# A change to a kernel

A Trainium2 kernel in Tile. Each change is traced through the code before it is run; then its result is given, and at the end why.

## The kernel

This version passes the check below.

~~~python
from contextlib import ExitStack
import concourse.bass as bass
import concourse.tile as tile
from concourse import mybir
from concourse.bass import ts
from concourse.masks import make_identity
from concourse._compat import with_exitstack
F32 = mybir.dt.float32
BF16 = mybir.dt.bfloat16
U16 = mybir.dt.uint16
I32 = mybir.dt.int32
AF = mybir.ActivationFunctionType
ALU = mybir.AluOpType
AX = mybir.AxisListType
PSUM = bass.MemoryType.PSUM
DRAM = bass.MemoryType.DRAM
P = 128
BIG = 3.0e38
LORA_SCALE = 32.0 / 64.0
MIX_SCALE = 32.0 / 16.0
def quantizer_tables(nc, work, const, psum, cb):
    K = cb.shape[1]
    T = K - 1
    levels = K.bit_length() - 1
    assert K == 1 << levels
    top = work.tile([P, 1], F32, name="top")
    nc.vector.tensor_reduce(top, cb, AX.X, ALU.max, apply_absolute_value=True)
    nc.vector.tensor_scalar(top, top, 1e-8, None, ALU.max)
    rtop = work.tile([P, 1], F32, name="rtop")
    nc.vector.reciprocal(rtop, top)
    nc.vector.tensor_scalar(cb, cb, rtop, None, ALU.mult)
    t = work.tile([P, T], F32, name="t")
    nc.vector.tensor_tensor(t, cb[:, 0:T], cb[:, 1:K], ALU.add)
    nc.vector.tensor_scalar(t, t, 0.5, None, ALU.mult)
    lo = work.tile([P, 1], F32, name="lo0")
    hi = work.tile([P, 1], F32, name="hi0")
    nc.vector.memset(lo, -BIG)
    nc.vector.memset(hi, BIG)
    for d in range(levels):
        n = 1 << d
        first, apart = (K >> (d + 1)) - 1, K >> d
        node = t[:, first : first + (n - 1) * apart + 1 : apart]
        lo2 = work.tile([P, n, 2], F32, name=f"lo{d + 1}")
        hi2 = work.tile([P, n, 2], F32, name=f"hi{d + 1}")
        nc.vector.tensor_copy(lo2[:, :, 0], lo)
        nc.vector.tensor_tensor(lo2[:, :, 1], lo, node, ALU.max)
        nc.vector.tensor_tensor(hi2[:, :, 0], hi, node, ALU.min)
        nc.vector.tensor_copy(hi2[:, :, 1], hi)
        lo, hi = (a.rearrange("p n c -> p (n c)") for a in (lo2, hi2))
    before = work.tile([P, T, T], F32, name="before")
    nc.gpsimd.memset(before, 0.0)
    for m in range(1, T):
        nc.gpsimd.memset(before[:, m, 0:m], 1.0)
    place = work.tile([P, T], F32, name="place")
    nc.vector.tensor_reduce(place, before, AX.X, ALU.add)
    def inner(a, n):
        return a.unsqueeze(1).to_broadcast([P, n, a.shape[1]])
    def outer(a, n):
        return a.unsqueeze(2).to_broadcast([P, a.shape[1], n])
    less = work.tile([P, T, T], F32, name="less")
    nc.vector.tensor_tensor(less, inner(t, T), outer(t, T), ALU.is_equal)
    nc.vector.tensor_tensor(before, before, less, ALU.mult)
    nc.vector.tensor_tensor(less, inner(t, T), outer(t, T), ALU.is_lt)
    nc.vector.tensor_tensor(less, less, before, ALU.add)
    rank = work.tile([P, T], F32, name="rank")
    nc.vector.tensor_reduce(rank, less, AX.X, ALU.add)
    nc.vector.tensor_tensor(less, inner(rank, T), outer(place, T), ALU.is_equal)
    nc.vector.tensor_tensor(less, less, inner(t, T), ALU.mult)
    tsort = work.tile([P, T], F32, name="tsort")
    nc.vector.tensor_reduce(tsort, less, AX.X, ALU.add)
    leaf = work.tile([P, T, K], F32, name="leaf")
    below = work.tile([P, T, K], F32, name="below")
    nc.vector.tensor_tensor(leaf, outer(tsort, K), inner(lo, T), ALU.is_ge)
    nc.vector.tensor_tensor(below, outer(tsort, K), inner(hi, T), ALU.is_lt)
    nc.vector.tensor_tensor(leaf, leaf, below, ALU.mult)
    nc.vector.tensor_tensor(leaf, leaf, inner(cb, T), ALU.mult)
    step = psum.tile([P, T], F32, name="step")
    nc.vector.tensor_reduce(step, leaf, AX.X, ALU.add)
    neg_t = const.tile([P, T], F32, name="neg_t")
    nc.vector.tensor_scalar(neg_t, tsort, -1.0, 0.0, ALU.mult, ALU.add)
    return neg_t, step
def exp_exact(nc, work, out, x):
    shape = list(x.shape)
    v = nc.vector
    v.tensor_scalar(x, x, -87.0, 88.0, ALU.max, ALU.min)
    k = work.tile(shape, F32, name="exp_k")
    half = 1.5 * 2.0**23
    v.tensor_scalar(k, x, 1.44269504088896341, half, ALU.mult, ALU.add)
    v.tensor_scalar(k, k, half, None, ALU.subtract)
    r = work.tile(shape, F32, name="exp_r")
    v.scalar_tensor_tensor(r, k, -0.693359375, x, ALU.mult, ALU.add)
    v.scalar_tensor_tensor(r, k, 2.12194440e-4, r, ALU.mult, ALU.add)
    y = work.tile(shape, F32, name="exp_y")
    v.tensor_scalar(y, r, 1.9875691500e-4, None, ALU.mult)
    for c in (1.3981999507e-3, 8.3334519073e-3, 4.1665795894e-2, 1.6666665459e-1, 5.0000001201e-1):
        v.scalar_tensor_tensor(y, y, c, r, ALU.add, ALU.mult)
    v.tensor_tensor(y, y, r, ALU.mult)
    v.tensor_tensor(y, y, r, ALU.add)
    bits = work.tile(shape, I32, name="exp_bits")
    v.tensor_scalar(bits, k, 127.0, float(1 << 23), ALU.add, ALU.mult)
    v.scalar_tensor_tensor(out, y, 1.0, bits.bitcast(F32), ALU.add, ALU.mult)
@with_exitstack
def adaln_ffn_kernel(
    ctx: ExitStack,
    tc: tile.TileContext,
    xT: bass.AP,
    codebook: bass.AP,
    weight: bass.AP,
    scale_log: bass.AP,
    lora_A: bass.AP,
    lora_B: bass.AP,
    lora_BT: bass.AP,
    wbT: bass.AP,
    bias: bass.AP,
    raT: bass.AP,
    bwT: bass.AP,
    cores: bass.AP,
    outT: bass.AP,
):
    nc = tc.nc
    D, N = xT.shape
    NS, _, NM, _ = weight.shape
    NB = wbT.shape[0]
    OQ = wbT.shape[3]
    O = NB * OQ
    BC = OQ // 4
    NOB = O // P
    NI = D // P
    R = lora_A.shape[0]
    NRA = raT.shape[2]
    Q = bwT.shape[0]
    E = NRA - Q
    K = codebook.shape[0]
    T = K - 1
    F = NM * P
    RP = 32
    TG = 1024
    HT = TG // 2
    QT = TG // 4
    NG = N // TG
    NSUB = TG // P
    OUTER = [1, 5, 6, 2, 3, 7, 4]
    INNER = [1, 6, 2, 5, 7, 3, 4]
    slot = {m: i for i, m in enumerate(OUTER)}
    place = {m: i for i, m in enumerate((1, 2, 4, 5, 6, 3, 7))}
    NK = NS // 4
    HB = NK * 2
    strip = [j * NK + k for k in range(NK) for j in range(4)]
    const = ctx.enter_context(tc.tile_pool(name="const", bufs=1))
    dram = ctx.enter_context(tc.tile_pool(name="dram", bufs=1, space=DRAM))
    rac = const.tile([P, NS, RP], F32, name="rac")
    nc.gpsimd.memset(rac, 0.0)
    cb = const.tile([P, K], F32, name="cb")
    ident = const.tile([P, P], F32, name="ident")
    ones = const.tile([P, 1], F32, name="ones")
    accs = [const.tile([P, HT], F32, name=f"accs_{h}") for h in range(2)]
    cores_sb = const.tile([P, 4, RP], F32, name="cores_sb")
    bw_sb = const.tile([P, NOB // 4, P], F32, name="bw_sb")
    def constants():
        make_identity(nc, ident)
        nc.gpsimd.memset(cores_sb, 0.0)
        nc.gpsimd.tensor_copy(ones, ident[:, Q : Q + 1])
        for j in range(1, 4):
            nc.gpsimd.tensor_tensor(ones, ones, ident[:, RP * j + Q : RP * j + Q + 1], ALU.add)
        for j in range(4):
            nc.sync.dma_start(cores_sb[:, j, 0:Q], cores)
            for rows, what in ((slice(RP * j, RP * j + Q), bwT), (slice(RP * j + Q, RP * j + Q + 1), bias)):
                nc.sync.dma_start(bw_sb[rows], what.rearrange("q (n j p) -> q j n p", j=4, p=P)[:, j])
    wc_dram = [dram.tile([P, 4, NB, 4, BC], F32, name=f"wc_dram{g}") for g in range(NK)]
    s_dram = dram.tile([7, 7, P, NK, OQ], F32, name="s_dram")
    UP = {1: 0, 2: 1, 7: 2, 4: 3}
    MORE = {5: 0, 6: 1, 3: 2}
    PAIRS = [(1, 2), (7, 4), (5, 6), (3,)]
    cols = {}
    def columns(g, b, up, more):
        cols[g, b] = {
            "up": up.rearrange("p (j b a c) -> p j b a c", j=4, b=2, a=2),
            "more": more.rearrange("p (j b a c) -> p j b a c", j=3, b=2, a=2),
        }
    def fetch(g, b):
        for j in range(4):
            ih, col = j // 2, j % 2
            nc.sync.dma_start(
                cols[g, b]["up"][:, ih::2, col],
                wc_dram[g][:, j, b].rearrange("p (h a) c -> p h a c", a=2),
            )
    def outer_w(v, g, b):
        up, more = cols[g, b]["up"], cols[g, b]["more"]
        def t(out, in0, in1, op):
            out, in0, in1 = (x.rearrange("p b a c -> p (b a c)") for x in (out, in0, in1))
            v.tensor_tensor(out, in0, in1, op)
        t(more[:, 0], up[:, 2], up[:, 3], ALU.add)
        t(more[:, 1], more[:, 0], up[:, 0], ALU.subtract)
        t(up[:, 2], up[:, 0], up[:, 2], ALU.subtract)
        t(more[:, 2], up[:, 1], more[:, 1], ALU.subtract)
    def inner_w(v, z, w11, w21, w12, w22):
        v.tensor_tensor(z[:, :, 0], w21, w22, ALU.add)
        v.tensor_tensor(z[:, :, 1], z[:, :, 0], w11, ALU.subtract)
        v.tensor_tensor(z[:, :, 3], w11, w21, ALU.subtract)
        v.tensor_tensor(z[:, :, 2], w12, z[:, :, 1], ALU.subtract)
    def some(g, b, ms):
        which, at = ("up", UP) if ms[0] in UP else ("more", MORE)
        return cols[g, b][which][:, at[ms[0]] : at[ms[0]] + len(ms)]
    def inner_some(v, g, b, ms, z):
        z = z.rearrange("p (o m c) -> p o m c", o=2, m=4)
        y = some(g, b, ms)
        inner_w(v, z[:, 0 : len(ms)], *(y[:, :, c, a] for c in range(2) for a in range(2)))
        cols[g, b][ms] = z
    def put(g, b, ms, q=nc.sync):
        c = ts(b, BC)
        y, z = some(g, b, ms), cols[g, b][ms]
        step = slot[ms[-1]] - slot[ms[0]] or 1
        to = s_dram[slot[ms[0]] : slot[ms[-1]] + 1 : step].rearrange("k m p g o -> p k m g o")
        for n in range(len(ms)):
            q.dma_start(to[:, n, 1:3, g, c], y[:, n, 1])
            q.dma_start(to[:, n, 3:7, g, c], z[:, n])
        q.dma_start(to[:, :, 0, g, c], y[:, :, 0, 0])
    with ExitStack() as sa:
        sa.enter_context(tc.manual_schedule())
        lap = sa.enter_context(tc.tile_pool(name="lap", bufs=4))
        big = sa.enter_context(tc.tile_pool(name="big", bufs=1))
        wcp = sa.enter_context(tc.tile_pool(name="wcp", bufs=3))
        wpool = sa.enter_context(tc.tile_pool(name="wpool", bufs=2))
        psum_t = sa.enter_context(tc.tile_pool(name="psum_t", bufs=1, space=PSUM))
        psum_d = sa.enter_context(tc.tile_pool(name="psum_d", bufs=1, space=PSUM))
        psum_m = sa.enter_context(tc.tile_pool(name="psum_m", bufs=3, space=PSUM))
        psum_a = sa.enter_context(tc.tile_pool(name="psum_a", bufs=2, space=PSUM))
        acc = [psum_a.tile([P, HT], F32, tag="acc", name=f"acc_{h}") for h in range(2)]
        ca = sa.enter_context(tc.tile_pool(name="ca", bufs=1))
        scale = ca.tile([P, NS, NM], F32, name="scale")
        rscale = ca.tile([P, NS, NM], F32, name="rscale")
        lora_BT_sb = ca.tile([2 * R, 2, 4, P], F32, name="lora_BT_sb")
        zp = sa.enter_context(tc.tile_pool(name="zp", bufs=2))
        strips = {}
        def load_w(i):
            w = wpool.tile([P, NM, P], F32, tag="w", name=f"w_{i}")
            nc.sync.dma_start(w, weight[strip[i]])
            strips.setdefault(i, {})["w"] = w
        def load_la(i):
            la = lap.tile([2 * R, P], F32, tag="la", name=f"la_{i}")
            for h in range(2):
                nc.sync.dma_start(la[h * R : h * R + R], lora_A[:, ts(strip[i], P)])
            strips.setdefault(i, {})["la"] = la
        with tc.tile_pool(name="tables", bufs=1) as tables:
            log = tables.tile([P, NS * NM], F32, name="log")
            nc.scalar.dma_start(log, scale_log.rearrange("p s m -> p (s m)"))
            for h in range(2):
                nc.scalar.dma_start(
                    lora_BT_sb[h * R : h * R + R], lora_BT.rearrange("r (f h n p) -> r h f n p", h=2, n=4, p=P)[:, h]
                )
            nc.sync.dma_start(cb, codebook.partition_broadcast(P))
            load_w(0)
            for i in range(3):
                load_la(i)
            load_w(1)
            exp_exact(nc, tables, scale.rearrange("p s m -> p (s m)"), log)
            nc.vector.reciprocal(rscale, scale)
            neg_t, step = quantizer_tables(nc, tables, const, psum_t, cb)
        mpool = sa.enter_context(tc.tile_pool(name="mpool", bufs=2))
        ypool = sa.enter_context(tc.tile_pool(name="ypool", bufs=1))
        apool = sa.enter_context(tc.tile_pool(name="apool", bufs=3))
        spool = sa.enter_context(tc.tile_pool(name="spool", bufs=2))
        xsp = sa.enter_context(tc.tile_pool(name="xsp", bufs=4))
        cl = sa.enter_context(tc.tile_pool(name="cl", bufs=1))
        lora_B_sb = zp.tile([P, NM, R], F32, tag="z", name="lora_B_sb")
        nc.sync.dma_start(lora_B_sb, lora_B.rearrange("(m p) r -> p m r", p=P))
        NST = NB // 2
        wb = []
        for b in range(NST):
            t = big.tile([P, NM, OQ], F32, name=f"wb_{b}")
            for h in range(2):
                m = ts(h, NM // 2)
                (nc.sync if h == 0 else nc.scalar).dma_start(t[:, m, :], wbT[b][:, m, :])
            wb.append(t)
        ra_sb = cl.tile([P, NM, NRA], F32, name="ra_sb")
        nc.sync.dma_start(ra_sb, raT)
        NC = 4
        CM = NM // NC
        stream = [(b, c) for c in range(NC) for b in range(NST, NB)]
        stream += [(b, c) for b in range(NST, NB) for c in range(NC)] * NS
        pieces = []
        def load_piece(q=nc.sync):
            if len(pieces) < len(stream):
                b, c = stream[len(pieces)]
                t = wcp.tile([P, CM, OQ], F32, tag="wbp", name=f"wbp_{len(pieces)}")
                q.dma_start(t, wbT[b][:, ts(c, CM), :])
                pieces.append(t)
        for _ in range(3):
            load_piece()
        taken = iter(range(len(stream)))
        def delta(i, f):
            d = psum_d.tile([P, NM // 2, P], F32, tag="d", name=f"d_{i}_{f}")
            for n in range(4):
                for h in range(2):
                    rows = slice(h * R, h * R + R)
                    nc.tensor.matmul(
                        d[:, 4 * h + n, :], lora_BT_sb[rows, f, n, :], strips[i]["la"][rows],
                        start=True, stop=True,
                    )
            strips[i]["d"] = d
        def half(i, f, t):
            return strips[i][t][:, ts(f, NM // 2), :]
        def new_a(i):
            strips[i]["a"] = apool.tile([P, NM, P], F32, tag="a", name=f"a_{i}")
        def scaled(i, f):
            if f == 0:
                new_a(i)
            nc.scalar.mul(half(i, f, "a"), strips[i]["d"], LORA_SCALE)
        def normalize(i, f):
            w = half(i, f, "w")
            if i == 0:
                nc.vector.scalar_tensor_tensor(w, strips[i]["d"], LORA_SCALE, w, ALU.mult, ALU.add)
            else:
                nc.gpsimd.tensor_tensor(w, w, half(i, f, "a"), ALU.add)
            r = rscale[:, strip[i], ts(f, NM // 2)]
            nc.gpsimd.tensor_tensor(w, w, r.unsqueeze(2).to_broadcast([P, NM // 2, P]), ALU.mult)
        def first_level(i):
            a = strips[i]["a"]
            nc.gpsimd.tensor_copy(a.rearrange("p m i -> p (m i)"), cb[:, 0:1].to_broadcast([P, F]))
        def quantize(i, at):
            q = strips[i]["w"].rearrange("p m i -> p (m i)")
            a = strips[i]["a"].rearrange("p m i -> p (m i)")
            for r in range(T):
                above = mpool.tile([P, F], BF16, tag="above", name=f"above_{i}_{r}")
                nc.scalar.activation(above, q, AF.Relu, bias=neg_t[:, r : r + 1])
                nc.vector.copy_predicated(
                    a, above.bitcast(U16), step[:, r : r + 1].to_broadcast([P, F])
                )
                for do in at.get(r, []):
                    do()
        def straight_through(i):
            for h in range(2):
                m = ts(h, NM // 2)
                w, a = strips[i]["w"][:, m, :], strips[i]["a"][:, m, :]
                sc = scale[:, strip[i], m].unsqueeze(2).to_broadcast([P, NM // 2, P])
                v = nc.vector if i == NS - 1 and h == 0 else nc.gpsimd
                v.tensor_tensor(a, a, w, ALU.subtract)
                v.tensor_tensor(a, a, w, ALU.add)
                v.tensor_tensor(a, a, sc, ALU.mult)
        lora_c = cl.tile([2 * R, NB // 2, OQ], F32, name="lora_c")
        lora_r = cl.tile([R, NRA], F32, name="lora_r")
        def lora_columns(pair):
            ps = psum_m.tile([P, OQ], F32, tag="m", name=f"lc_{pair}")
            for c in range(NC):
                bs = (2 * pair, 2 * pair + 1)
                t = [wb[b][:, ts(c, CM), :] if b < NST else pieces[next(taken)] for b in bs]
                for m in range(CM):
                    for h in range(2):
                        nc.tensor.matmul(
                            ps[h * R : h * R + R],
                            lora_B_sb[:, CM * c + m, :],
                            t[h][:, m, :],
                            start=c == 0 and m == 0,
                            stop=c == NC - 1 and m == CM - 1,
                            tile_position=(0, h * R),
                            skip_group_check=True,
                        )
                if bs[1] >= NST:
                    load_piece()
                    load_piece()
            nc.scalar.mul(lora_c[:, pair, :], ps, LORA_SCALE)
        def lora_router():
            ps = psum_m.tile([P, OQ], F32, tag="m", name="lc_r")
            for m in range(NM):
                nc.tensor.matmul(
                    ps[:R, :NRA], lora_B_sb[:, m, :], ra_sb[:, m, :], start=(m == 0), stop=(m == NM - 1)
                )
            nc.scalar.mul(lora_r, ps[:R, :NRA], LORA_SCALE)
        def low_rank(i, b, ps):
            rows = slice(b % 2 * R, b % 2 * R + R)
            nc.tensor.matmul(ps, strips[i]["la"][rows], lora_c[rows, b // 2, :], start=False, stop=True)
        def multiply(i, b, c):
            if c == 0:
                strips[i][b] = psum_m.tile([P, OQ], F32, tag="m", name=f"m_{i}_{b}")
            ps = strips[i][b]
            t = wb[b][:, ts(c, CM), :] if b < NST else pieces[next(taken)]
            for m in range(CM):
                nc.tensor.matmul(
                    ps, strips[i]["a"][:, CM * c + m, :], t[:, m, :], start=c == 0 and m == 0, stop=False
                )
            if c == NC - 1:
                low_rank(i, b, ps)
            if b >= NST:
                load_piece(nc.scalar if i == NS - 1 else nc.sync)
        def multiply_router(i):
            ps = psum_m.tile([P, OQ], F32, tag="m", name=f"m_{i}_r")
            for m in range(NM):
                nc.tensor.matmul(
                    ps[:, :NRA], strips[i]["a"][:, m, :], ra_sb[:, m, :], start=(m == 0), stop=False
                )
            nc.tensor.matmul(ps[:, :NRA], strips[i]["la"][:R], lora_r, start=False, stop=True)
            strips[i]["r"] = ps
        def keep(i, b):
            out = spool.tile([P, 4, BC], F32, tag="out", name=f"out_{i}_{b}")
            nc.scalar.copy(out.rearrange("p q c -> p (q c)"), strips[i][b])
            (nc.scalar if i == NS - 1 else nc.sync).dma_start(wc_dram[i // 4][:, i % 4, b], out)
        def keep_router(i):
            nc.scalar.copy(rac[:, strip[i], 0:NRA], strips[i]["r"][:, :NRA])
        def load_route(i):
            strips[i]["x"] = []
            for n in range(4):
                x = xsp.tile([P, 2 * HT], F32, tag="xs", name=f"xs_{i}_{n}")
                nc.sync.dma_start(x, xT[ts(strip[i], P), ts(n, 2 * HT)])
                strips[i]["x"].append(x)
        def route(i):
            for n in range(8):
                j = n % 4
                nc.tensor.matmul(
                    acc[n // 4][RP * j : RP * j + RP],
                    rac[:, strip[i], :],
                    strips[i]["x"][n // 2][:, ts(n % 2, HT)],
                    start=i == 0,
                    stop=i == NS - 1,
                    tile_position=(0, RP * j),
                    skip_group_check=True,
                )
        first = {}
        def first_fetch(h):
            g = NK - 1
            t = ypool.tile([P, 2048], F32, tag="up", name=f"first_{h}")
            z = ypool.tile([P, 1536], F32, tag="more", name=f"first_z_{h}")
            first[h] = (
                t[:, 0:1024].rearrange("p (b a k c) -> p b a k c", b=2, a=2, k=2),
                z[:, 0:1024].rearrange("p (o m c) -> p o m c", o=1, m=4),
            )
            for col in range(2):
                for a in range(2):
                    nc.sync.dma_start(first[h][0][:, col, a], wc_dram[g][:, col, ts(h, 2), a])
        def first_make(h):
            y, z = first[h]
            y = y.rearrange("p b a k c -> p b a (k c)")
            inner_w(nc.gpsimd, z, *(y[:, c : c + 1, a] for c in range(2) for a in range(2)))
        def first_put(h):
            y, z = first[h]
            y = y.rearrange("p b a k c -> p b a (k c)")
            c = ts(h, 2 * BC)
            to = s_dram[slot[1]].rearrange("m p g o -> p m g o")
            nc.sync.dma_start(to[:, 0, NK - 1, c], y[:, 0, 0])
            nc.sync.dma_start(to[:, 1:3, NK - 1, c], y[:, 1])
            nc.sync.dma_start(to[:, 3:7, NK - 1, c], z[:, 0])
        made = {5: [(0, 0)], 6: [(0, 1)], 7: [(0, 2)], 8: [(0, 3)], 9: [(1, 0)], 10: [(1, 1)],
                11: [(1, 2)], 12: [(1, 3)], 13: [(2, 0), (2, 1)], 14: [(2, 2), (2, 3)]}
        new_a(0)
        first_level(0)
        for f in range(2):
            delta(0, f)
            normalize(0, f)
        constants()
        for i in range(NS):
            at = {}
            def behind(r, f, *args):
                at.setdefault(r, []).append(lambda: f(*args))
            if i > 1:
                route(i - 2)
            if i + 1 < NS:
                delta(i + 1, 0)
                if i > 0:
                    behind(3, load_w, i + 1)
                behind(4, scaled, i + 1, 0)
                behind(8, normalize, i + 1, 0)
                behind(21, scaled, i + 1, 1)
                behind(23, normalize, i + 1, 1)
                behind(26, first_level, i + 1)
            if i > 1:
                behind(1, keep, i - 2, 1)
                behind(1, keep, i - 2, 3)
            if i > 0:
                behind(9, load_route, i - 1)
                for c in range(NC):
                    for b in (2, 0):
                        behind(2 + 3 * c, multiply, i - 1, b, c)
                behind(13, multiply_router, i - 1)
                if i + 1 < NS:
                    behind(13, delta, i + 1, 1)
                behind(16, keep, i - 1, 0)
                behind(17, keep, i - 1, 2)
                for c in range(NC):
                    for b in (3, 1):
                        behind((17, 19, 22, 25)[c], multiply, i - 1, b, c)
                behind(18, keep_router, i - 1)
                if i + 2 < NS:
                    behind(20, load_la, i + 2)
            else:
                behind(13, delta, i + 1, 1)
                behind(24, lora_columns, 0)
                behind(26, lora_columns, 1)
                behind(28, lora_router)
            for n, (g, b) in enumerate(made.get(i, [])):
                step_of = (10, 11, 14, 15, 17, 19, 22) if len(made[i]) == 1 else (
                    (4, 5, 8, 9, 10, 12, 14) if n == 0 else (17, 18, 21, 22, 24, 26, 29)
                )
                def begin(g, b):
                    columns(
                        g, b,
                        ypool.tile([P, 2048], F32, tag="up", name=f"up_{g}_{b}"),
                        ypool.tile([P, 1536], F32, tag="more", name=f"more_{g}_{b}"),
                    )
                    fetch(g, b)
                def inner_pair(g, b, ms):
                    z = zp.tile([P, 1024], F32, tag="z", name=f"z_{g}_{b}_{ms[0]}")
                    inner_some(nc.gpsimd, g, b, ms, z)
                behind(3 if len(made[i]) == 1 else 15 * n + 1, begin, g, b)
                r = step_of
                behind(r[0], outer_w, nc.gpsimd, g, b)
                behind(r[1], inner_pair, g, b, PAIRS[0])
                behind(r[1], inner_pair, g, b, PAIRS[1])
                behind(r[2], put, g, b, PAIRS[0])
                behind(r[3], put, g, b, PAIRS[1])
                behind(r[4], inner_pair, g, b, PAIRS[2])
                behind(r[4], inner_pair, g, b, PAIRS[3])
                behind(r[5], put, g, b, PAIRS[2])
                behind(r[6], put, g, b, PAIRS[3])
            if i == NS - 1:
                for h in range(2):
                    behind(9 * h + 2, first_fetch, h)
                    behind(9 * h + 6, first_make, h)
                    behind(9 * h + 9, first_put, h)
            quantize(i, at)
            straight_through(i)
        last = NS - 1
        route(last - 1)
        load_route(last)
        keep(last - 1, 1)
        keep(last - 1, 3)
        for bs in ((2, 0), (3, 1)):
            for c in range(NC):
                for b in bs:
                    multiply(last, b, c)
            if bs[0] == 2:
                multiply_router(last)
            for b in reversed(bs):
                keep(last, b)
            if bs[0] == 2:
                keep_router(last)
        route(last)
        for h in range(2):
            nc.scalar.copy(accs[h], acc[h])
    ctx.enter_context(tc.manual_schedule())
    def pool(name, bufs=1, **kwargs):
        return ctx.enter_context(tc.tile_pool(name=name, bufs=bufs, reuse_waits="tile", **kwargs))
    xpA = pool("xpA")
    mpU = pool("mpU")
    xp = pool("xp")
    tp = pool("tp")
    xrp = pool("xrp", 2)
    stp = pool("stp", 3)
    mp5 = pool("mp5")
    cp = pool("cp", 3)
    mpC = pool("mpC")
    mp1 = pool("mp1")
    up = pool("up")
    rp = pool("rp")
    ps_z = pool("ps_z", 3, space=PSUM)
    ps_m = pool("ps_m", 2, space=PSUM)
    home = {"M1": mp1, "M5": mp5, "U2": mpU, "C12": mpC}
    xTr = xT.rearrange("(c p) t -> p c t", p=P)
    outr = outT.rearrange("(c p) t -> p c t", p=P)
    state = {}
    live = {}
    def load_x(tag, g, ih, th):
        x = (xpA if tag == "xA" else xp).tile([P, HB, HT], F32, tag=tag, name=f"{tag}_{g}_{ih}{th}")
        for h in range(2):
            c = ts(h, HB // 2)
            nc.sync.dma_start(x[:, c], xTr[:, ts(2 * ih + h, HB // 2), ts(2 * g + th, HT)])
        live[tag] = x
    def load_s(n):
        k, m = OUTER[n // 7 % 7], INNER[n % 7]
        s = stp.tile([P, NK, OQ], F32, tag="s", name=f"s_{n}")
        nc.sync.dma_start(s, s_dram[slot[k], place[m]])
        state["s", n] = s
    def blk(x, a, b):
        return x[:, a * NK : (a + 1) * NK, b * QT : (b + 1) * QT]
    def outer(out, in0, in1, piece):
        c = ts(piece, HB // 4)
        nc.vector.tensor_tensor(live[out][:, c], live[in0][:, c], live[in1][:, c], ALU.subtract)
    OPERAND = {1: "xA", 5: "xB", 6: "xC", 2: "xA", 3: "xB", 7: "xA", 4: "xC"}
    def inner(n, t):
        x = live[OPERAND[OUTER[n % 7]]]
        out = tp.tile([P, NK, QT], F32, tag=f"t{t}", name=f"t{t}_{n}")
        state["t", n, t] = out
        in0, in1 = {
            1: lambda: (blk(x, 0, 1), blk(x, 0, 0)),
            2: lambda: (blk(x, 1, 1), state["t", n, 1]),
            3: lambda: (blk(x, 1, 1), blk(x, 0, 1)),
            4: lambda: (state["t", n, 2], blk(x, 1, 0)),
        }[t]()
        nc.vector.tensor_tensor(out, in0, in1, ALU.subtract)
    def product(n):
        o, m = n // 7, INNER[n % 7]
        x = live[OPERAND[OUTER[o % 7]]]
        rhs = {1: (0, 0), 2: (1, 0), 3: (1, 1)}.get(m)
        rhs = blk(x, *rhs) if rhs else state["t", o, {4: 4, 5: 1, 6: 2, 7: 3}[m]]
        s = state["s", n]
        more = m in (2, 3)
        key = {1: "a", 2: "a", 6: "b", 5: "c", 3: "c", 7: "d", 4: "e"}[m]
        if not more:
            state["z", o, key] = ps_z.tile([P, NK, QT], F32, tag="z", name=f"z_{n}")
        z = state["z", o, key]
        per = 512 // QT
        for c in range(NK):
            for k in range(NK):
                nc.tensor.matmul(
                    z[:, c, :],
                    s[:, k, ts(c, P)],
                    rhs[:, k, :],
                    start=not more and k == 0 and c % per == 0,
                    stop=k == NK - 1 and c % per == per - 1,
                    skip_group_check=True,
                )
    def bufs(g):
        return {t: state.get((t, g)) for t in ("M1", "M5", "U2", "C12")}
    def new(t, g):
        state[t, g] = home[t].tile([P, HB, HT], F32, tag=t, name=f"{t}_{g}")
        return state[t, g]
    def temp(t, o):
        state[t, o] = up.tile([P, NK, QT], F32, tag=t, name=f"{t}_{o}")
        return state[t, o]
    def block(g, o, a, b, ps, how):
        kind = OUTER[o % 7]
        add = ALU.subtract if kind == 4 else ALU.add
        t = {1: "M1", 5: "M5", 6: "U2", 2: "M1", 3: "C12", 7: "U2", 4: "U2"}[kind]
        dst = blk(state[t, g], a, b)
        if kind in (1, 5):
            nc.scalar.copy(dst, ps) if how is None else how(dst)
        elif kind == 6:
            m1 = blk(state["M1", g], a, b)
            if how is None:
                nc.vector.tensor_tensor(dst, ps, m1, ALU.add)
            else:
                how(dst)
                nc.gpsimd.tensor_tensor(dst, dst, m1, ALU.add)
        elif how is None:
            nc.vector.tensor_tensor(dst, dst, ps, add)
        else:
            c = cp.tile([P, NK, QT], F32, tag="c", name=f"c_{o}_{a}{b}")
            how(c)
            nc.gpsimd.tensor_tensor(dst, dst, c, add)
    def after(n):
        o, m = n // 7, INNER[n % 7]
        g = o // 7
        z = {k: state.get(("z", o, k)) for k in "abcde"}
        if m == 1:
            if OUTER[o % 7] in (1, 5, 6):
                new({1: "M1", 5: "M5", 6: "U2"}[OUTER[o % 7]], g)
            nc.scalar.copy(temp("m1", o), z["a"])
        elif m == 6:
            nc.vector.tensor_tensor(temp("u2", o), z["b"], state["m1", o], ALU.add)
        elif m == 2:
            block(g, o, 0, 0, z["a"], None)
        elif m == 5:
            nc.scalar.copy(temp("m5", o), z["c"])
        elif m == 7:
            nc.vector.tensor_tensor(temp("u3", o), z["d"], state["u2", o], ALU.add)
            block(
                g, o, 1, 1, None,
                lambda d: nc.gpsimd.tensor_tensor(d, state["u3", o], state["m5", o], ALU.add),
            )
        elif m == 3:
            block(
                g, o, 0, 1, None,
                lambda d: nc.vector.tensor_tensor(d, z["c"], state["u2", o], ALU.add),
            )
        elif m == 4:
            block(
                g, o, 1, 0, None,
                lambda d: nc.vector.tensor_tensor(d, state["u3", o], z["e"], ALU.subtract),
            )
    def join(t, g, parts):
        u = state["U2", g]
        m5 = state["M5", g]
        out = new("C12", g) if t == "C12" else m5
        for a in range(2):
            for b in range(2):
                nc.gpsimd.tensor_tensor(blk(out, a, b), blk(u, a, b), blk(m5, a, b), ALU.add)
    def logits(g):
        ps = ps_m.tile([P, 4, P], F32, tag="m", name=f"ra_{g}")
        for n in range(4):
            nc.tensor.matmul(ps[:, n], accs[g // 2][:, ts(n, P)], ident, start=True, stop=True)
        state["ra", g] = ps
    def softmax(g):
        ra = rp.tile([P, NSUB, NRA], F32, tag="ra", name=f"ra_sb_{g}")
        for h in range(2):
            c = RP * (2 * (g % 2) + h)
            nc.vector.tensor_copy(ra[:, 4 * h : 4 * h + 4, :], state["ra", g][:, :, c : c + NRA])
        lg = ra[:, :, Q:NRA]
        stat = rp.tile([P, NSUB], F32, tag="stat", name=f"stat_{g}")
        nc.vector.tensor_reduce(stat, lg, AX.X, ALU.max)
        e = rp.tile([P, NSUB, E], F32, tag="e", name=f"e_{g}")
        nc.vector.tensor_tensor(e, lg, stat.unsqueeze(2).to_broadcast([P, NSUB, E]), ALU.subtract)
        nc.scalar.activation(e, e, AF.Exp)
        total = rp.tile([P, NSUB], F32, tag="total", name=f"total_{g}")
        nc.vector.tensor_reduce(total, e, AX.X, ALU.add)
        nc.vector.reciprocal(total, total)
        nc.vector.tensor_tensor(e, e, total.unsqueeze(2).to_broadcast([P, NSUB, E]), ALU.mult)
        z = rp.tile([P, NSUB, E, Q], F32, tag="zt", name=f"zt_{g}")
        for j in range(NSUB):
            nc.vector.tensor_tensor(
                z[:, j],
                e[:, j, :].unsqueeze(2).to_broadcast([P, E, Q]),
                ra[:, j, 0:Q].unsqueeze(1).to_broadcast([P, E, Q]),
                ALU.mult,
            )
        state["zt", g] = z.rearrange("p j e r -> p j (e r)")
    def flip(g, h):
        z = state["zt", g]
        ps = ps_m.tile([P, HT], F32, tag="m", name=f"zt_ps_{g}_{h}")
        for j in range(4):
            nc.tensor.transpose(ps[:, ts(j, P)], z[:, 4 * h + j, :], ident)
        nc.scalar.copy(z[:, 4 * h : 4 * h + 4, :].rearrange("p j c -> p (j c)"), ps)
    def mix(g, h):
        if h == 0:
            state["mx", g] = rp.tile([P, TG], F32, tag="mx", name=f"mx_{g}")
        ps = ps_m.tile([P, HT], F32, tag="m", name=f"mx_ps_{g}_{h}")
        zt = state["zt", g][:, 4 * h : 4 * h + 4, :].rearrange("p j c -> p (j c)")
        nc.tensor.matmul(ps, cores_sb.rearrange("p g q -> p (g q)"), zt, start=True, stop=True)
        nc.scalar.activation(
            state["mx", g][:, ts(h, HT)], ps, AF.Identity, bias=ones, scale=MIX_SCALE
        )
    def rest(t, g, ph, th, pair):
        out = state[t, g]
        c = slice(2 * pair, 2 * pair + 2)
        for d in range(2):
            ob = HB * ph + 2 * pair + d
            j = ob % 4
            ps = ps_m.tile([P, HT], F32, tag="m", name=f"r_{t}_{g}_{pair}{d}")
            nc.tensor.matmul(
                ps,
                bw_sb[RP * j : RP * j + Q + 1, ob // 4, :],
                state["mx", g][RP * j : RP * j + Q + 1, ts(th, HT)],
                start=True,
                stop=True,
            )
            state["r", d] = ps
        for d in range(2):
            o = out[:, 2 * pair + d, :]
            nc.vector.tensor_tensor(o, o, state["r", d], ALU.add)
        nc.gpsimd.tensor_tensor(out[:, c], out[:, c], state["xr", t, pair], ALU.add)
    def load_r(t, g, ph, th, pair):
        xr = xrp.tile([P, 2, HT], F32, tag="xr", name=f"xr_{t}_{g}_{pair}")
        nc.sync.dma_start(xr, xTr[:, HB * ph + 2 * pair : HB * ph + 2 * pair + 2, ts(2 * g + th, HT)])
        state["xr", t, pair] = xr
    def store(t, g, ph, th, pair):
        c = HB * ph + 2 * pair
        nc.sync.dma_start(outr[:, c : c + 2, ts(2 * g + th, HT)], state[t, g][:, 2 * pair : 2 * pair + 2])
    early, late = {}, {}
    def at(where, n, f, *args):
        where.setdefault(n, []).append((f, args))
    at(early, 1, lambda g: load_x("xC", g, 1, 1))
    at(early, 8, lambda g: load_x("xA", g, 1, 0))
    at(early, 15, lambda g: load_x("xB", g, 1, 1))
    at(early, 29, lambda g: load_x("xA", g, 0, 1))
    at(early, 43, lambda g: g + 1 < NG and (load_x("xA", g + 1, 0, 0), load_x("xB", g + 1, 0, 1)))
    for i in range(4):
        at(late, 1 + i, lambda g, i: outer("xB", "xB", "xA", i), i)
        at(late, 8 + i, lambda g, i: outer("xC", "xC", "xB", i), i)
        at(late, 22 + i, lambda g, i: outer("xC", "xC", "xA", i), i)
        at(late, 30 + i, lambda g, i: outer("xA", "xB", "xA", i), i)
    at(late, 12, logits)
    at(late, 12, softmax)
    at(late, 15, lambda g: (flip(g, 0), flip(g, 1)))
    at(late, 17, lambda g: (mix(g, 0), mix(g, 1)))
    at(late, 22, lambda g: join("C12", g, None))
    at(late, 43, lambda g: join("C22", g, None))
    for t, n, ph, th in (("M1", 29, 0, 0), ("C12", 36, 0, 1), ("M5", 44, 1, 1), ("U2", 50, 1, 0)):
        for pair in range(4):
            at(late, n + pair - 1, lambda g, *a: load_r(a[0], g, *a[1:]), t, ph, th, pair)
            at(late, n + pair, lambda g, *a: rest(a[0], g, *a[1:]), t, ph, th, pair)
            at(late, n + pair + 2, lambda g, *a: store(a[0], g, *a[1:]), t, ph, th, pair)
    def last_fetch(b, t):
        buf = home[t].tile([P, 4096], F32, tag=t, name=f"last_{b}")
        columns(NK - 1, b, buf[:, 0:2048], buf[:, 2048:3584])
        fetch(NK - 1, b)
    def last_make(b, q):
        v, g = nc.vector, NK - 1
        outer_w(v, g, b)
        for pair in (((5, 6), (2, 7)), ((3,), (4,))):
            for ms in pair:
                inner_some(v, g, b, ms, cp.tile([P, 1024], F32, tag="c", name=f"lz_{b}_{ms[0]}"))
            for ms in pair:
                put(g, b, ms, q)
    NP = 49
    total = NP * NG
    for n in range(3):
        load_s(n)
    load_x("xA", 0, 0, 0)
    last_fetch(0, "U2")
    last_fetch(2, "M5")
    last_make(0, nc.sync)
    last_make(2, nc.sync)
    load_x("xB", 0, 0, 1)
    last_fetch(1, "C12")
    last_fetch(3, "U2")
    for t in (1, 2):
        inner(0, t)
    begun = {
        0: [lambda: last_make(1, nc.gpsimd)],
        1: [lambda: last_make(3, nc.gpsimd)],
    }
    def do(where, n):
        for g in range(NG):
            for f, args in where.get(n - NP * g, []):
                f(g, *args)
    for n in range(total + 8):
        do(early, n)
        o, j = n // 7, n % 7
        if n < total:
            product(n)
        do(late, n)
        for f in begun.get(n, []):
            f()
        if o < total // 7:
            if j == 0:
                inner(o, 3)
            if j == 2:
                inner(o, 4)
            if j in (5, 6) and o + 1 < total // 7:
                inner(o + 1, j - 4)
        if n + 3 < total and n < total:
            load_s(n + 3)
        if 1 <= n <= total:
            after(n - 1)
def _layouts(
    x, condB_codebook, L0_cond_weight, L0_cond_scale_log, L0_cond_lora_A, L0_cond_lora_B,
    L0_ffn_W_base, L0_ffn_b_base, L0_ffn_A_w, L0_ffn_B_w, L0_ffn_router_w, L0_ffn_cores,
):
    import numpy as np
    a = {k: np.asarray(v) for k, v in locals().items() if k != "np"}
    O, D = a["L0_cond_weight"].shape
    nm, ns, nb = O // P, D // P, 4
    ra = np.concatenate([a["L0_ffn_A_w"], a["L0_ffn_router_w"]], axis=0)
    return {
        "xT": a["x"].reshape(-1, D).T,
        "codebook": a["condB_codebook"],
        "weight": a["L0_cond_weight"].reshape(nm, P, ns, P).transpose(2, 1, 0, 3),
        "scale_log": a["L0_cond_scale_log"].reshape(nm, P, ns).transpose(1, 2, 0),
        "lora_A": a["L0_cond_lora_A"],
        "lora_B": a["L0_cond_lora_B"],
        "lora_BT": a["L0_cond_lora_B"].T,
        "wbT": a["L0_ffn_W_base"].T.reshape(nm, P, 4, nb, -1).transpose(3, 1, 0, 2, 4).reshape(nb, P, nm, -1),
        "bias": a["L0_ffn_b_base"].reshape(1, -1),
        "raT": ra.T.reshape(nm, P, -1).transpose(1, 0, 2),
        "bwT": a["L0_ffn_B_w"].T,
        "cores": a["L0_ffn_cores"].reshape(-1, a["L0_ffn_cores"].shape[2]),
    }
def kernel(**inputs):
    import numpy as np
    import concourse.bacc as bacc
    from concourse.bass_utils import run_bass_kernel_spmd
    shape = np.asarray(inputs["x"]).shape
    nc = bacc.Bacc("TRN2", target_bir_lowering=False, num_devices=1)
    arrays, args = {}, []
    for name, v in _layouts(**inputs).items():
        v = np.ascontiguousarray(v)
        arrays[f"in_{name}"] = v
        args.append(
            nc.dram_tensor(f"in_{name}", v.shape, mybir.dt.from_np(v.dtype), kind="ExternalInput").ap()
        )
    n, d = shape[0] * shape[1], shape[2]
    args.append(nc.dram_tensor("outT", (d, n), F32, kind="ExternalOutput").ap())
    with tile.TileContext(nc) as tc:
        adaln_ffn_kernel(tc, *args)
    r = run_bass_kernel_spmd(nc, [arrays], core_ids=[0])
    return np.ascontiguousarray(r.results[0]["outT"].T).reshape(shape)
~~~

## The check

Each version is built for the chip and then run in the instruction-level simulator with its race detector on. The run must end, and the outputs must be finite and agree with the reference within bounds. A version can fail by a data race, a semaphore race, a deadlock, NaN or inf, wrong values, a read of memory that it has not written, or a refusal by the build. The simulator fills memory that was never written with NaN and refuses most reads of bytes that still belong to an earlier tile. Tile gives a tile its slot at its first write; tiles of one tag take their slots in the order in which the code first writes them, while other ready work may be reordered; a deadlock over slots is found when the kernel is built.

## Change 1, to the kernel above

~~~diff
--- before.py
+++ after.py
@@ -78,7 +78,12 @@
     nc.vector.tensor_reduce(step, leaf, AX.X, ALU.add)
     neg_t = const.tile([P, T], F32, name="neg_t")
     nc.vector.tensor_scalar(neg_t, tsort, -1.0, 0.0, ALU.mult, ALU.add)
-    return neg_t, step
+    base = const.tile([P, 3], F32, name="base")
+    nc.vector.tensor_tensor(base[:, 0:1], step[:, 0:1], cb[:, 0:1], ALU.subtract)
+    nc.vector.tensor_copy(base[:, 2:3], step[:, 0:1])
+    nc.vector.tensor_tensor(base[:, 1:2], step[:, 1:2], base[:, 2:3], ALU.subtract)
+    nc.vector.tensor_copy(base[:, 2:3], tsort[:, 1:2])
+    return neg_t, step, base
 def exp_exact(nc, work, out, x):
     shape = list(x.shape)
     v = nc.vector
@@ -255,8 +260,9 @@
             load_w(1)
             exp_exact(nc, tables, scale.rearrange("p s m -> p (s m)"), log)
             nc.vector.reciprocal(rscale, scale)
-            neg_t, step = quantizer_tables(nc, tables, const, psum_t, cb)
+            neg_t, step, base = quantizer_tables(nc, tables, const, psum_t, cb)
         mpool = sa.enter_context(tc.tile_pool(name="mpool", bufs=2))
+        mpool0 = sa.enter_context(tc.tile_pool(name="mpool0", bufs=1))
         ypool = sa.enter_context(tc.tile_pool(name="ypool", bufs=1))
         apool = sa.enter_context(tc.tile_pool(name="apool", bufs=3))
         spool = sa.enter_context(tc.tile_pool(name="spool", bufs=2))
@@ -276,8 +282,7 @@
         nc.sync.dma_start(ra_sb, raT)
         NC = 4
         CM = NM // NC
-        stream = [(b, c) for c in range(NC) for b in range(NST, NB)]
-        stream += [(b, c) for b in range(NST, NB) for c in range(NC)] * NS
+        stream = [(b, c) for b in range(NST, NB) for c in range(NC)] * (NS + 1)
         pieces = []
         def load_piece(q=nc.sync):
             if len(pieces) < len(stream):
@@ -314,19 +319,33 @@
                 nc.gpsimd.tensor_tensor(w, w, half(i, f, "a"), ALU.add)
             r = rscale[:, strip[i], ts(f, NM // 2)]
             nc.gpsimd.tensor_tensor(w, w, r.unsqueeze(2).to_broadcast([P, NM // 2, P]), ALU.mult)
-        def first_level(i):
-            a = strips[i]["a"]
-            nc.gpsimd.tensor_copy(a.rearrange("p m i -> p (m i)"), cb[:, 0:1].to_broadcast([P, F]))
+        def level_0(i, f, part):
+            q, a = half(i, f, "w"), half(i, f, "a")
+            if part == 0:
+                strips[i]["sg"] = mpool0.tile([P, NM // 2, P], BF16, tag="sg", name=f"sg_{i}_{f}")
+                nc.scalar.activation(strips[i]["sg"], q, AF.Relu, bias=neg_t[:, 0:1])
+            sg = strips[i]["sg"]
+            if part == 1:
+                nc.scalar.activation(sg, sg, AF.Sign)
+            if part == 2:
+                nc.scalar.activation(a, sg, AF.Identity, bias=cb[:, 0:1], scale=base[:, 0:1])
+        def level_1(i, f):
+            lv = mpool0.tile([P, NM // 2, P], F32, tag="lv", name=f"lv_{i}_{f}")
+            strips[i]["lv"] = lv
+            nc.gpsimd.tensor_scalar(lv, half(i, f, "w"), base[:, 2:3], base[:, 1:2], ALU.is_gt, ALU.mult)
+        def both_levels(i, f):
+            a = half(i, f, "a")
+            nc.gpsimd.tensor_tensor(a, a, strips[i]["lv"], ALU.add)
         def quantize(i, at):
             q = strips[i]["w"].rearrange("p m i -> p (m i)")
             a = strips[i]["a"].rearrange("p m i -> p (m i)")
-            for r in range(T):
+            for r in range(2, T):
                 above = mpool.tile([P, F], BF16, tag="above", name=f"above_{i}_{r}")
                 nc.scalar.activation(above, q, AF.Relu, bias=neg_t[:, r : r + 1])
                 nc.vector.copy_predicated(
                     a, above.bitcast(U16), step[:, r : r + 1].to_broadcast([P, F])
                 )
-                for do in at.get(r, []):
+                for do in at.get(r - 2, []):
                     do()
         def straight_through(i):
             for h in range(2):
@@ -342,8 +361,7 @@
         def lora_columns(pair):
             ps = psum_m.tile([P, OQ], F32, tag="m", name=f"lc_{pair}")
             for c in range(NC):
-                bs = (2 * pair, 2 * pair + 1)
-                t = [wb[b][:, ts(c, CM), :] if b < NST else pieces[next(taken)] for b in bs]
+                t = [wb[pair][:, ts(c, CM), :], pieces[next(taken)]]
                 for m in range(CM):
                     for h in range(2):
                         nc.tensor.matmul(
@@ -355,9 +373,7 @@
                             tile_position=(0, h * R),
                             skip_group_check=True,
                         )
-                if bs[1] >= NST:
-                    load_piece()
-                    load_piece()
+                load_piece()
             nc.scalar.mul(lora_c[:, pair, :], ps, LORA_SCALE)
         def lora_router():
             ps = psum_m.tile([P, OQ], F32, tag="m", name="lc_r")
@@ -366,9 +382,13 @@
                     ps[:R, :NRA], lora_B_sb[:, m, :], ra_sb[:, m, :], start=(m == 0), stop=(m == NM - 1)
                 )
             nc.scalar.mul(lora_r, ps[:R, :NRA], LORA_SCALE)
-        def low_rank(i, b, ps):
-            rows = slice(b % 2 * R, b % 2 * R + R)
-            nc.tensor.matmul(ps, strips[i]["la"][rows], lora_c[rows, b // 2, :], start=False, stop=True)
+        def low_rank(i, bs):
+            for b in bs:
+                rows = slice(b // NST * R, b // NST * R + R)
+                nc.tensor.matmul(
+                    strips[i][b], strips[i]["la"][rows], lora_c[rows, b % NST, :],
+                    start=False, stop=True,
+                )
         def multiply(i, b, c):
             if c == 0:
                 strips[i][b] = psum_m.tile([P, OQ], F32, tag="m", name=f"m_{i}_{b}")
@@ -378,8 +398,6 @@
                 nc.tensor.matmul(
                     ps, strips[i]["a"][:, CM * c + m, :], t[:, m, :], start=c == 0 and m == 0, stop=False
                 )
-            if c == NC - 1:
-                low_rank(i, b, ps)
             if b >= NST:
                 load_piece(nc.scalar if i == NS - 1 else nc.sync)
         def multiply_router(i):
@@ -439,55 +457,68 @@
             nc.sync.dma_start(to[:, 1:3, NK - 1, c], y[:, 1])
             nc.sync.dma_start(to[:, 3:7, NK - 1, c], z[:, 0])
         made = {5: [(0, 0)], 6: [(0, 1)], 7: [(0, 2)], 8: [(0, 3)], 9: [(1, 0)], 10: [(1, 1)],
-                11: [(1, 2)], 12: [(1, 3)], 13: [(2, 0), (2, 1)], 14: [(2, 2), (2, 3)]}
+                11: [(1, 2)], 12: [(1, 3)], 13: [(2, 0)], 14: [(2, 1), (2, 2)], 15: [(2, 3)]}
+        def products(i, bs, c):
+            for b in bs:
+                multiply(i, b, c)
+            if c == NC - 1:
+                low_rank(i, bs)
         new_a(0)
-        first_level(0)
         for f in range(2):
             delta(0, f)
             normalize(0, f)
+            for part in range(3):
+                level_0(0, f, part)
+            level_1(0, f)
+            both_levels(0, f)
         constants()
         for i in range(NS):
             at = {}
             def behind(r, f, *args):
                 at.setdefault(r, []).append(lambda: f(*args))
             if i > 1:
+                products(i - 2, (3, 1), NC - 1)
                 route(i - 2)
+                behind(5, keep, i - 2, 3)
+                behind(6, keep, i - 2, 1)
             if i + 1 < NS:
                 delta(i + 1, 0)
                 if i > 0:
                     behind(3, load_w, i + 1)
-                behind(4, scaled, i + 1, 0)
+                behind(7, scaled, i + 1, 0)
                 behind(8, normalize, i + 1, 0)
-                behind(21, scaled, i + 1, 1)
-                behind(23, normalize, i + 1, 1)
-                behind(26, first_level, i + 1)
-            if i > 1:
-                behind(1, keep, i - 2, 1)
-                behind(1, keep, i - 2, 3)
+                for f, (a, b, c, d, e) in enumerate(((10, 12, 14, 12, 15), (16, 19, 21, 17, 22))):
+                    behind(a, level_0, i + 1, f, 0)
+                    behind(b, level_0, i + 1, f, 1)
+                    behind(c, level_0, i + 1, f, 2)
+                    behind(d, level_1, i + 1, f)
+                    behind(e, both_levels, i + 1, f)
+                behind(13, scaled, i + 1, 1)
+                behind(14, normalize, i + 1, 1)
             if i > 0:
                 behind(9, load_route, i - 1)
-                for c in range(NC):
-                    for b in (2, 0):
-                        behind(2 + 3 * c, multiply, i - 1, b, c)
+                for c in range(2):
+                    behind(2 + 3 * c, products, i - 1, (2, 0), c)
+                if i + 1 < NS:
+                    behind(7, delta, i + 1, 1)
+                for c in range(2, NC):
+                    behind(2 + 3 * c, products, i - 1, (2, 0), c)
                 behind(13, multiply_router, i - 1)
-                if i + 1 < NS:
-                    behind(13, delta, i + 1, 1)
-                behind(16, keep, i - 1, 0)
                 behind(17, keep, i - 1, 2)
-                for c in range(NC):
-                    for b in (3, 1):
-                        behind((17, 19, 22, 25)[c], multiply, i - 1, b, c)
-                behind(18, keep_router, i - 1)
+                behind(18, keep, i - 1, 0)
+                for c in range(NC - 1):
+                    behind((17, 20, 23)[c], products, i - 1, (3, 1), c)
+                behind(22, keep_router, i - 1)
                 if i + 2 < NS:
                     behind(20, load_la, i + 2)
             else:
-                behind(13, delta, i + 1, 1)
-                behind(24, lora_columns, 0)
-                behind(26, lora_columns, 1)
-                behind(28, lora_router)
+                behind(7, delta, i + 1, 1)
+                behind(22, lora_columns, 0)
+                behind(24, lora_columns, 1)
+                behind(26, lora_router)
             for n, (g, b) in enumerate(made.get(i, [])):
-                step_of = (10, 11, 14, 15, 17, 19, 22) if len(made[i]) == 1 else (
-                    (4, 5, 8, 9, 10, 12, 14) if n == 0 else (17, 18, 21, 22, 24, 26, 29)
+                step_of = (9, 10, 13, 14, 17, 20, 22) if len(made[i]) == 1 else (
+                    (4, 6, 8, 9, 13, 15, 16) if n == 0 else (19, 22, 24, 25, 26, 27, 28)
                 )
                 def begin(g, b):
                     columns(
@@ -499,7 +530,7 @@
                 def inner_pair(g, b, ms):
                     z = zp.tile([P, 1024], F32, tag="z", name=f"z_{g}_{b}_{ms[0]}")
                     inner_some(nc.gpsimd, g, b, ms, z)
-                behind(3 if len(made[i]) == 1 else 15 * n + 1, begin, g, b)
+                behind(3 if len(made[i]) == 1 else 16 * n + 1, begin, g, b)
                 r = step_of
                 behind(r[0], outer_w, nc.gpsimd, g, b)
                 behind(r[1], inner_pair, g, b, PAIRS[0])
@@ -512,23 +543,23 @@
                 behind(r[6], put, g, b, PAIRS[3])
             if i == NS - 1:
                 for h in range(2):
-                    behind(9 * h + 2, first_fetch, h)
-                    behind(9 * h + 6, first_make, h)
-                    behind(9 * h + 9, first_put, h)
+                    behind(3 * h + 23, first_fetch, h)
+                    behind(3 * h + 24, first_make, h)
+                    behind(3 * h + 25, first_put, h)
             quantize(i, at)
             straight_through(i)
         last = NS - 1
+        products(last - 1, (3, 1), NC - 1)
         route(last - 1)
         load_route(last)
+        keep(last - 1, 3)
         keep(last - 1, 1)
-        keep(last - 1, 3)
         for bs in ((2, 0), (3, 1)):
             for c in range(NC):
-                for b in bs:
-                    multiply(last, b, c)
+                products(last, bs, c)
             if bs[0] == 2:
                 multiply_router(last)
-            for b in reversed(bs):
+            for b in bs:
                 keep(last, b)
             if bs[0] == 2:
                 keep_router(last)
~~~

### Trace

1. Hunks in order.
   - `quantizer_tables` returns a new const tile `base` [P,3].
   - New pool `mpool0` (bufs=1), tags "sg" and "lv".
   - `stream` is reordered.
   - `first_level` becomes `level_0`, `level_1` and `both_levels`; `quantize` starts at r=2 and looks up `at.get(r - 2)`.
   - `lora_columns` pairs b with b+2 and calls one `load_piece` per chunk; `low_rank` takes a list of b and indexes `b // NST`, `b % NST`.
   - `made` changes, and `products` wraps `multiply`. The last (3,1) chunk moves to the next strip's start.
   - Slots of keeps, deltas, scaled, puts and first_* move; the tail reorders keeps.

2. Sizes. The slot constants give T=31 (K=32), NK=4, NS=16, NM=16, F=2048, OQ=512, R=64, Q=16, E=8, NRA=24. The callback index is now 0..28. The largest index used is 28 (`first_put` h=1 at 3+25, and the last put of a double `made`). Nothing is dropped.

3. Is `base` right? Column 0 is step0−cb0. Column 2 holds step0 while column 1 becomes step1−step0, then column 2 becomes t1. All of it is VectorE with tracked dependencies, and each instruction has at most one PSUM input (`step`), so the rule that a second PSUM input reads as zeros is not met. `cb` is already normalized in place.

4. Does the level arithmetic match? The old code gave cb0, then step0 above t0, then step1 above t1. Now `sg` = Sign(Relu(q−t0)) is 0 or 1, and `scale=base[:, 0:1]`, `bias=cb[:, 0:1]` give cb0 or about step0. `is_gt` against t1, times step1−step0, adds the second rise. Thresholds are sorted, so above t1 implies above t0. The sums differ from the exact levels by fp32 rounding only, and levels from r=2 up still overwrite. bf16 keeps the sign of a positive Relu result. It closes on values.

5. Who writes `a` and `w` first? Strip 0: `new_a(0)`, `normalize(0, f)` from PSUM `d`, then part 2 writes the whole half of `a` before `both_levels` reads it. Later strips, f=0: scaled 7, normalize 8, parts 10/12/14, `level_1` 12, `both_levels` 15. For f=1: scaled 13, normalize 14, parts 16/19/21, `level_1` 17, `both_levels` 22. `sg` of f=0 ends at 14 before f=1 takes it at 16; `lv` ends at 15 before 17. The GpSimd operands are all in SBUF.

6. `psum_d` has one slot. At index 7 `scaled(i+1,0)` is appended before `delta(i+1,1)`, so the name `d` still means half 0 when scaled reads it. The matmul then waits for that read. Half 1 is read at 13, and the next `delta(i+2,0)` comes at the next strip. No cycle.

7. Pieces. The stream is (2,0..3),(3,0..3), seventeen times. `lora_columns(0)` takes (2,0..3), `lora_columns(1)` takes (3,0..3). Each strip takes b=2 for four chunks, then b=3, the last at the next strip's start, before the next b=2. Eight for the low rank plus 8·16 equals 8·17. `lora_c` rows h·R of column `pair` hold b=pair+2h. `low_rank` reads rows `b // 2 * R`, column `b % 2`: b=2 gives rows 64.., column 0. Correct.

8. Do deferred products outlive their buffers? `products(i - 2, (3, 1), NC - 1)` runs at the start of strip i. a_{i+1} takes the slot of a_{i-2} (bufs=3) at index 7, later. la_{i+2} takes la_{i-2}'s slot (bufs=4) at index 20, later. Both close.

9. `psum_m` has three slots, with order 2,0,r,3,1 per strip. Tile 2 of strip j takes r_{j-1}'s slot, copied out at 22. Tile 0 takes 3_{j-1}'s, but products start at index 2 while `behind(5, keep, i - 2, 3)` is later in the text. Can this be a cycle? That keep needs PE work from the strip's start, ahead of index 2 on TensorE. ScalarE before it has only thresholds, none needing tile 0. Its output slot needs earlier DMAs. On the sync queue the b=2 `load_piece` waits only for b=2 matmuls, issued before b=0's. So TensorE waits briefly and ScalarE advances.

10. The second such place: tile 3 takes tile 2's slot, whose keep at 17 is appended before the products at 17. Tile 1 takes tile 0's slot, whose keep is at 18. ScalarE between them has no PE need from after that point: `level_0` at 16 and 19 reads only `w`. The b=3 load waits for b=3 matmuls only. Tile r takes 1_{j-1}'s slot, kept at 6 and written at 13. The graph is acyclic. It holds provided the builder lets ScalarE go on while TensorE's first write lacks a slot; the printed lines do not show `manual_schedule`'s internals.

11. Transform order. `made[15]` puts last at 22, then `first_fetch(0)` takes tags "up"/"more" at 23; `first_put(0)` at 25 precedes `first_fetch(1)` at 26. In strip 14 the first item's last put is at 16 and the second begins at 17. "z" (bufs=2): puts 8,9 precede pair tiles at 13; 24,25 precede 26. Fetches read `wc_dram` columns written earlier: (2,0) in strip 13 follows keep(11,0) of strip 12 at 18; (2,1) in strip 14 follows strip 13's index 6. `first_fetch(0)` reads strips 12 and 13, the last kept at 5 and 6 of strip 15.

12. SBUF bytes, first phase.
    - const 2048+128+512+32+4096+512+2048+128+32 = 9536
    - lap 2048, big 65536, wcp 24576, wpool 16384, ca 6144, zp 8192
    - mpool 8192, mpool0 2048+4096 = 6144
    - ypool 14336, apool 24576, spool 4096, xsp 16384
    - cl 1536+4096+96 = 5728

    The total is 211872. The Trainium skill's SBUF page gives about 208 KiB usable (212992), so 1120 remain. The second phase is 201792+9536 = 211328. PSUM is 1+2+3+2 = 8 banks, unchanged.

13. Tail: `keep(last - 1, 3)` precedes `keep(last - 1, 1)` and the last products, so tile 0 finds its slot copied out. `low_rank` stops both groups before their keeps. Each accumulating tile has its own bank, so one `start` cannot clear another's written bits, which the Trainium skill's PSUM page says would happen inside one bank on the quadrants that the `start` writes.

14. Weighing. No wrong value or unwritten read was found. The riskiest new access is the first write of tile 0 in `products(i - 1, (2, 0), 0)` before the keep at 5; it closes on that keep depending only on PE work issued earlier. The margin of about 1,000 bytes comes second. The forecast is a pass, with a slot deadlock as the main doubt.

Verdict before the run: it passes the check (chance of passing: 70 in 100).

### Result

The version passed the check. It also gave the right result on a Trainium2 chip.

## Why change 1 passed

A near version deadlocked:

~~~text
DeadlockException: Deadlock detected!
Tile first_0_4924 (needed by I-4926, InstDMACopy from kernel.py::446) is waiting for a slot of tag 'up' of pool 'ypool' (bufs=1); all of that tag's slots are held by up_2_2_4890.
If the tiles on a line above must be live at the same time, raise bufs= for their tag or give some of them another tag.
  line 889, in kernel: with tile.TileContext(nc) as tc:
~~~

From that version to this one:

~~~diff
--- before.py
+++ after.py
@@ -458,5 +458,5 @@
             nc.sync.dma_start(to[:, 3:7, NK - 1, c], z[:, 0])
         made = {5: [(0, 0)], 6: [(0, 1)], 7: [(0, 2)], 8: [(0, 3)], 9: [(1, 0)], 10: [(1, 1)],
-                11: [(1, 2)], 12: [(1, 3)], 13: [(2, 0)], 14: [(2, 1)], 15: [(2, 2), (2, 3)]}
+                11: [(1, 2)], 12: [(1, 3)], 13: [(2, 0)], 14: [(2, 1), (2, 2)], 15: [(2, 3)]}
         def products(i, bs, c):
             for b in bs:
@@ -501,5 +501,5 @@
                     behind(2 + 3 * c, products, i - 1, (2, 0), c)
                 if i + 1 < NS:
-                    behind(5, delta, i + 1, 1)
+                    behind(7, delta, i + 1, 1)
                 for c in range(2, NC):
                     behind(2 + 3 * c, products, i - 1, (2, 0), c)
@@ -513,10 +513,12 @@
                     behind(20, load_la, i + 2)
             else:
-                behind(5, delta, i + 1, 1)
+                behind(7, delta, i + 1, 1)
                 behind(22, lora_columns, 0)
                 behind(24, lora_columns, 1)
                 behind(26, lora_router)
             for n, (g, b) in enumerate(made.get(i, [])):
-                step_of = (9, 10, 13, 14, 17, 20, 22) if n == 0 else (20, 22, 24, 25, 26, 27, 28)
+                step_of = (9, 10, 13, 14, 17, 20, 22) if len(made[i]) == 1 else (
+                    (4, 6, 8, 9, 13, 15, 16) if n == 0 else (19, 22, 24, 25, 26, 27, 28)
+                )
                 def begin(g, b):
                     columns(
@@ -529,5 +531,5 @@
                     z = zp.tile([P, 1024], F32, tag="z", name=f"z_{g}_{b}_{ms[0]}")
                     inner_some(nc.gpsimd, g, b, ms, z)
-                behind((3, 17)[n], begin, g, b)
+                behind(3 if len(made[i]) == 1 else 16 * n + 1, begin, g, b)
                 r = step_of
                 behind(r[0], outer_w, nc.gpsimd, g, b)
@@ -542,7 +544,7 @@
             if i == NS - 1:
                 for h in range(2):
-                    behind(9 * h + 7, first_fetch, h)
-                    behind(9 * h + 11, first_make, h)
-                    behind(9 * h + 14, first_put, h)
+                    behind(3 * h + 23, first_fetch, h)
+                    behind(3 * h + 24, first_make, h)
+                    behind(3 * h + 25, first_put, h)
             quantize(i, at)
             straight_through(i)
~~~

The easiest place to break was the single-slot `ypool` pair, tags `up` and `more`.

In the near version `made` gave strip 15 `[(2, 2), (2, 3)]`. With n = 0, `begin` took `up` at index 3, and the last put that reads `up` stood at 14; the puts at 20 and 22 read `more`. `first_fetch(0)` stood at `9 * h + 7` = 7, before even `outer_w` at 9. Its DMA on `nc.sync` needed the slot of `up_2_2`. The puts that still read `up_2_2` stand later on the same queue. The message names exactly this pair: `first_0_4924` waiting, `up_2_2_4890` holding. The second `begin` at 17 stood after the last put of `up_2_2`; only its `outer_w` at 20, which writes `more`, stood before the first item's put at 22, and that is on another queue (not run).

Now strip 15 makes only `[(2, 3)]`, with its last put at 22, and `first_fetch` stands at `3 * h + 23`: 23 and 26. `first_put(0)` at 25 precedes 26. Strip 14 carries two items: the first ends at 16 and the second begins at 17.

The rule is from the message and code: under a manual schedule with bufs=1, a use of the old tile that stands behind the new tile's first write on the same queue can never run; a use on another queue is safe only if it does not wait for that write.

The delta edit matters too. At index 5, `delta(i + 1, 1)` would rebind `strips[i]["d"]` before `scaled(i + 1, 0)` at 7, so half 0 would likely read half 1's delta (not run). At 7 the read is appended first.

The trace in hindsight. The forecast was right. Step 11 decided it: puts last at 22, then `first_fetch` at 23, and 16 before 17 in strip 14. Step 6 closed the `d` rebinding at index 7. No conclusion is false, but one detail of step 10 is: `level_0` at 19 is part 1, which reads `sg` and not `w`; it still needs nothing from TensorE after that point. The recounted sums agree: 211872 and 201792 + 9536 = 211328 bytes, about 1,000 left of about 208 KiB, and eight PSUM banks.

The pass settles the slot doubt of steps 9 and 10, that TensorE waits for the keep at 5 without a cycle, and the space margin. Step 10 rested on the unprinted inside of `manual_schedule`; step 2 inferred K = 32 and NS = 16 from constants, since the input shapes are not printed. Step 14 ranked the PSUM slot first, while the near version broke at `up`.

To carry over. When callbacks move between indices under a manual schedule, list for each bufs=1 tag the first write and last use of every tile in code order, and check that no new tile begins before the old one's last put. Check also that a name such as `strips[i]["d"]` is read before a later callback rebinds it.
